# A change to a kernel

A Trainium2 kernel in raw Bass. Each change is traced through the code before it is run; then its result is given, and at the end why.

## The inputs

From the reference program:

~~~python
kernel_name = 'mk_hybrid_d1_jaxref_r8_9cba43'
~~~

The reference program's inputs, by name, type and shape:

~~~text
L0_attn_a_x: float32 [32, 256, 128]
L0_attn_a_Wq: float32 [128, 128]
L0_attn_a_Wk: float32 [128, 128]
L0_attn_a_Wv: float32 [128, 128]
L0_attn_a_Walpha: float32 [128, 16]
L0_attn_a_Wbeta: float32 [128, 16]
L0_attn_a_A_log: float32 [16]
L0_attn_a_dt_bias: float32 [16]
L0_attn_a_Wgate: float32 [128, 128]
L0_attn_a_Wout: float32 [128, 128]
L0_attn_a_rms_w: float32 [8]
L0_attn_b_W_qkv: float32 [128, 384]
L0_attn_b_W_q_lsr: float32 [16, 8, 32]
L0_attn_b_W_k_lsr: float32 [16, 8, 32]
L0_attn_b_lsr_core: float32 [16, 32]
L0_attn_b_W_o: float32 [128, 128]
L0_ffn_Wg: float32 [128, 8]
L0_ffn_W1: float32 [8, 128, 512]
L0_ffn_b1: float32 [8, 512]
L0_ffn_W2: float32 [8, 512, 128]
L0_ffn_b2: float32 [8, 128]
~~~

## The kernel

This version passes the check below. Parts that the changes do not touch are left out, as marked.

~~~python
import math
from contextlib import ExitStack
import concourse.bass as bass
from concourse import mybir
F32 = mybir.dt.float32
F16 = mybir.dt.float16
BF16 = mybir.dt.bfloat16
ALU = mybir.AluOpType
ACT = mybir.ActivationFunctionType
AX_X = mybir.AxisListType.X
P = 128
E = 128
H = 16
D = E // H
B = 32
T = 256
HG = 4
HL = H // HG
TC = 16
NC = T // TC
Q = 4
W = TC * B
SD = HL * D * D
LN_EPS = 1e-5
RMS_EPS = 1e-6
# ... lines 26 to 48 stand in the diff
    def get(self, name):
        self.all.append(self.stack.enter_context(self.nc.semaphore(name)))
        return self.all[-1]
    def release(self):
        with self.nc.Block() as block:
            @block.gpsimd
# ... lines 55 to 58 left out
def setup_masks(nc, ctx, ident, head_ones):
    masks = ctx.enter_context(nc.semaphore("masks"))
    with nc.Block() as block:
        @block.gpsimd
        def _(pool):
            pool.memset(ident[:, :], 0.0).then_inc(masks, 1)
            pool.memset(head_ones[:, :], 1.0).then_inc(masks, 1)
            pool.wait_ge(masks, 2)
            pool.affine_select(out=ident[:, :], in_=ident[:, :], compare_op=ALU.not_equal, fill=1.0, base=0,
                               pattern=[[-1, P]], channel_multiplier=1).then_inc(masks, 1)
            ho = head_ones[:, :].rearrange("p (h d) -> p h d", d=D)
# ... lines 70 to 74 left out
def scan(nc, ctx, A, ident, head_ones, bank):
    with ExitStack() as tmp:
        def sb(name, shape, dt=F32):
            return tmp.enter_context(nc.sbuf_tensor(name, shape, dt))
        def sem(name):
            return ctx.enter_context(nc.semaphore(name))
        ps_t, ps_k, ps_q, ps_v, ps_a, ps_g, ps_n, ps_o = bank
# ... lines 82 to 87 stand in the diff
        wk, wq, wv, wg, wab, wout = (sb(n, [P, E]) for n in ("wk", "wq", "wv", "wg", "wab", "wout"))
        rmsw = sb("rmsw", [P, 1])
        dt_bias = sb("dt_bias", [P, HL])
        a_log = sb("a_log", [P, HL])
        neg_a = sb("neg_a", [P, HL])
        xin = [sb(f"xin{p}", [P, Q, E]) for p in range(2)]
        xres = [sb(f"xres{p}", [P, Q, E]) for p in range(2)]
        x1 = [sb(f"x1_{p}", [P, Q, E]) for p in range(2)]
# ... lines 96 to 98 left out
        rstd = sb("rstd", [P, Q])
        xn = sb("xn", [P, Q, E])
        xT = sb("xT", [P, W])
        ksq, qsq, klog, qlog, krinv, qrinv, kE, qE, vE, aS = (
            sb(n, [P, W]) for n in ("ksq", "qsq", "klog", "qlog", "krinv", "qrinv", "kE", "qE", "vE", "aS"))
        vS = sb("vS", [P, W])
        kS, qS, gE = ([sb(f"{n}{p}", [P, W]) for p in range(2)] for n in ("kS", "qS", "gE"))
        gabs, gexp, gln, glog, gsig, gR = (sb(n, [P, W]) for n in ("gabs", "gexp", "gln", "glog", "gsig", "gR"))
        kabS = [sb(f"kabS{p}", [P, W]) for p in range(2)]
        (z, nz, nab, u, u2, urec, s1, s2, poly, zp, dtt, dlog, eb, eb1, mbeta) = (
            sb(n, [P, TC, HL]) for n in ("z", "nz", "nab", "u", "u2", "urec", "s1", "s2", "poly", "zp", "dtt",
                                         "dlog", "eb", "eb1", "mbeta"))
        polyb = sb("polyb", [P, TC, HL])
        alpha, mab = ([sb(f"{n}{p}", [P, TC, HL]) for p in range(2)] for n in ("alpha", "mab"))
        states = sb("states", [P, TC, SD])
        prod = [sb(f"prod{p}", [P, TC, HL * D, D + 1]) for p in range(2)]
# ... lines 115 to 117 left out
        sq = sb("sq", [P, TC, SD])
        osq = sb("osq", [P, W])
        olog, orinv, ounit, oE, og = (sb(n, [P, W]) for n in ("olog", "orinv", "ounit", "oE", "og"))
        consts = sem("consts")
# ... lines 122 to 125 left out
        x_in = [sem(f"x_in{p}") for p in range(2)]
        x_res = [sem(f"x_res{p}") for p in range(2)]
        x1_out = [sem(f"x1_out{p}") for p in range(2)]
        stats_seen = sem("stats_seen")
        prep_dve, post_dve, prep_act, post_act, prep_pe, post_pe, prep_pool, post_pool = (
# ... lines 131 to 136 stand in the diff
        def prep_at(names, c, name):
            return c * len(names) + names.index(name) + 1
        def wait(eng, s, value):
            if not (isinstance(value, int) and value <= 0):
                eng.wait_ge(s, value)
        def run_chunks(eng, chunk):
            for p in range(2):
                chunk(0, p)
            with eng.Fori(1, NC // 2 - 1) as i:
                for p in range(2):
                    chunk(i, p)
            for p in range(2):
                chunk(NC // 2 - 1, p)
        def ahead(i, p):
            if isinstance(i, int) and i == NC // 2 - 1 and p:
                return None
            return (i, 1) if p == 0 else (i + 1, 0)
        def behind(i, p):
            if isinstance(i, int) and i == 0 and p == 0:
                return None
            return (i - 1, 1) if p == 0 else (i, 0)
        xc = A["x"].rearrange("b (c q l) e -> c l b q e", q=Q, l=4)
        x1c = A["x1"].rearrange("b (c q l) e -> c l b q e", q=Q, l=4)
        block = tmp.enter_context(nc.Block())
        @block.sync
        def _(sp):
            for dst, src in ((wk, "Wk"), (wq, "Wq"), (wv, "Wv"), (wg, "Wgate"), (wout, "Wout")):
                sp.dma_start(dst[:, :], A[src]).then_inc(weights, 16)
# ... lines 165 to 171 left out
            sp.wait_ge(consts, 1)
            wabv = wab[:, :].rearrange("p (g r) -> p g r", g=HG)
            sp.dma_start(wabv[:, :, 0:HL], A["Walpha"].rearrange("e (g r) -> e g r", g=HG)).then_inc(weights, 16)
            sp.dma_start(wabv[:, :, HL:2 * HL], A["Wbeta"].rearrange("e (g r) -> e g r", g=HG)).then_inc(weights, 16)
            def load(i, p):
                c = 2 * i + p
                wait(sp, prep_dve, prep_at(PREP, c - 2, "xn3") if not (isinstance(c, int) and c < 2) else 0)
                for l in range(4):
                    sp.dma_start(xin[p][32 * l:32 * l + 32, :, :], xc[c, l]).then_inc(x_in[p], 16)
            def load_res(i, p):
                c = 2 * i + p
                wait(sp, post_pe, prep_at(POST_PE, c - 2, "out") if not (isinstance(c, int) and c < 2) else 0)
                for l in range(4):
                    sp.dma_start(xres[p][32 * l:32 * l + 32, :, :], xc[c, l]).then_inc(x_res[p], 16)
            def store(i, p):
                c = 2 * i + p
                sp.wait_ge(post_act, prep_at(POST_ACT, c, "x1"))
                for l in range(4):
                    sp.dma_start(x1c[c, l], x1[p][32 * l:32 * l + 32, :, :]).then_inc(x1_out[p], 16)
            load(0, 0)
            def chunk(i, p):
                if ahead(i, p):
                    load(*ahead(i, p))
                load_res(i, p)
                if behind(i, p):
                    store(*behind(i, p))
            run_chunks(sp, chunk)
            store(NC // 2 - 1, 1)
            for p in range(2):
                sp.wait_ge(x1_out[p], 64 * (NC // 2))
        @block.gpsimd
        def _(pool):
            pool.memset(wab[:, :], 0.0).then_inc(consts, 1)
            pool.memset(eps_ln[:, :], LN_EPS).then_inc(consts, 1)
            pool.memset(eps_rms[:, :], RMS_EPS).then_inc(consts, 1)
            pool.memset(one[:, :], 1.0).then_inc(consts, 1)
# ... lines 208 to 213 stand in the diff
                if name == "gate":
                    pool.wait_ge(prep_act, prep_at(PREP_ACT, c, "gate_rows"))
                    if not (isinstance(c, int) and c < 2):
# ... lines 217 to 223 stand in the diff
                                          .to_broadcast([P, TC * HL, D]), ALU.mult)
                elif name == "minus_alpha_beta":
                    pool.wait_ge(prep_act, prep_at(PREP_ACT, c, "alpha"))
                    ins = g.tensor_tensor(mab[p][:, :, :], alpha[p][:, :, :], mbeta[:, :, :], ALU.mult)
                else:
                    pool.wait_ge(prep_pool, prep_at(PREP_POOL, c, "minus_alpha_beta"))
                    ins = g.tensor_tensor(kabS[p][:, :].rearrange("p (th i) -> p th i", i=D),
                                          kS[p][:, :].rearrange("p (th i) -> p th i", i=D),
                                          mab[p][:, :, :].rearrange("p t h -> p (t h)").unsqueeze(2)
                                          .to_broadcast([P, TC * HL, D]), ALU.mult)
                ins.then_inc(prep_pool, 1)
            def post(name, i, p):
                c = 2 * i + p
                if name == "o_unit":
                    pool.wait_ge(post_act, prep_at(POST_ACT, c, "o_rinv"))
                    ins = nc.gpsimd.tensor_tensor(ounit[:, :], oE[:, :], orinv[:, :], ALU.mult)
                else:
                    pool.wait_ge(post_pool, prep_at(POST_POOL, c, "o_unit"))
                    if not (isinstance(c, int) and c == 0):
                        pool.wait_ge(post_pe, prep_at(POST_PE, c - 1, "out"))
                    ins = nc.gpsimd.tensor_tensor(og[:, :], ounit[:, :], gE[p][:, :], ALU.mult)
                ins.then_inc(post_pool, 1)
            for name in PREP_POOL:
                prep(name, 0, 0)
            def chunk(i, p):
                c = 2 * i + p
                for t in range(TC):
# ... lines 251 to 258 stand in the diff
                        states[:, t, :].rearrange("p (h i j) -> p h i j", h=HL, i=D),
                        qb.to_broadcast([P, HL, D, D]), ALU.mult).then_inc(sq_ready, 1)
                    if behind(i, p):
                        for name in POST_POOL:
                            if POST_POOL_STEP[name] == t:
                                post(name, *behind(i, p))
                    if ahead(i, p):
                        for name in PREP_POOL:
                            if PREP_POOL_STEP[name] == t:
                                prep(name, *ahead(i, p))
            run_chunks(pool, chunk)
            for name in POST_POOL:
                post(name, NC // 2 - 1, 1)
        @block.tensor
        def _(pe):
            pe.wait_ge(weights, 16 * (5 + H + 2 * HG + 2))
            def prep(i, p):
                c = 2 * i + p
                pe.wait_ge(prep_dve, prep_at(PREP, c, "xn3"))
                for q in range(Q):
# ... lines 279 to 313 stand in the diff
                    ins = nc.tensor.matmul(ps_o[:, P * q:P * q + P], og[:, P * q:P * q + P], wout_rms[:, :],
                                           start=False, stop=(q == Q - 1))
# ... lines 316 to 346 stand in the diff
            def prep(name, i, p):
                c = 2 * i + p
                def need(s, names, what):
                    act.wait_ge(s, prep_at(names, c, what))
                if name == "rstd_log":
                    need(prep_dve, PREP, "aggr3")
                    ins = nc.scalar.activation(lnv[:, :], mv[:, :, 1], ACT.Ln, bias=eps_ln[:, :])
                elif name == "rstd":
                    need(prep_act, PREP_ACT, "rstd_log")
                    ins = nc.scalar.activation(rstd[:, :], lnv[:, :], ACT.Exp, scale=-0.5)
                elif name == "xT":
                    need(prep_pe, PREP_PE, "xT")
                    ins = nc.scalar.activation(xT[:, :], ps_t[:, :], ACT.Copy)
                elif name == "k_sq":
                    need(prep_pe, PREP_PE, "k")
                    ins = nc.scalar.activation(ksq[:, :], ps_k[:, :], ACT.Square)
                elif name == "q_sq":
                    need(prep_pe, PREP_PE, "q")
                    ins = nc.scalar.activation(qsq[:, :], ps_q[:, :], ACT.Square)
                elif name == "v_rows":
                    need(prep_pe, PREP_PE, "v")
                    ins = nc.scalar.activation(vE[:, :], ps_v[:, :], ACT.Copy, scale=-1.0)
                elif name == "gate_abs":
                    need(prep_pe, PREP_PE, "g")
                    ins = nc.scalar.activation(gabs[:, :], ps_g[:, :], ACT.Abs)
                elif name == "gate_exp":
                    need(prep_act, PREP_ACT, "gate_abs")
                    ins = nc.scalar.activation(gexp[:, :], gabs[:, :], ACT.Exp, scale=-1.0)
                elif name == "gate_ln":
                    need(prep_act, PREP_ACT, "gate_exp")
                    ins = nc.scalar.activation(gln[:, :], gexp[:, :], ACT.Ln, bias=one[:, :])
                elif name == "gate_sig":
                    need(prep_dve, PREP, "gate_log")
# ... lines 380 to 389 stand in the diff
                    ins = nc.scalar.activation(dst[:, :], src[:, :], ACT.Exp, scale=-0.5, bias=bias[:, :])
                elif name == "u":
                    need(prep_dve, PREP, "minus_abs_z")
                    ins = nc.scalar.activation(u[:, :, :], nab[:, :, :], ACT.Exp)
                elif name == "beta_exp":
                    need(prep_dve, PREP, "ab_scan")
                    zb = aS[:, :].rearrange("p (t r) -> p t r", t=TC)[:, :, HL:2 * HL]
                    ins = nc.scalar.activation(eb[:, :, :], zb, ACT.Exp, scale=-1.0)
                elif name == "alpha":
                    need(prep_dve, PREP, "decay_log")
                    ins = nc.scalar.activation(alpha[p][:, :, :], dlog[:, :, :], ACT.Exp)
                ins.then_inc(prep_act, 1)
            def post(name, i, p):
                c = 2 * i + p
                if name == "o_sq":
                    act.wait_ge(post_dve, prep_at(POST, c, "o_rows"))
# ... lines 406 to 412 stand in the diff
                        act.wait_ge(x1_out[p], 64 * i)
                    ins = nc.scalar.activation(x1[p][:, :, :].rearrange("p q e -> p (q e)"), ps_o[:, :], ACT.Copy)
                else:
                    act.wait_ge(post_act, prep_at(POST_ACT, c, "o_log"))
                    ins = nc.scalar.activation(orinv[:, :], olog[:, :], ACT.Exp, scale=-0.5)
                ins.then_inc(post_act, 1)
            for name in PREP_ACT:
                prep(name, 0, 0)
            def chunk(i, p):
                c = 2 * i + p
                for t in range(TC):
                    wait(act, state_ready, c * TC + t)
                    if t == 0:
                        act.wait_ge(prep_act, prep_at(PREP_ACT, c, "alpha"))
                    for h in range(HL):
                        ins = nc.scalar.activation(decayed[:, 64 * h:64 * h + 64],
                                                   states[:, (t - 1) % TC, 64 * h:64 * h + 64],
                                                   ACT.Copy, scale=alpha[p][:, t, h:h + 1])
                    ins.then_inc(decay_ready, 1)
                    if behind(i, p):
                        for name in POST_ACT:
                            if POST_ACT_STEP[name] == t:
                                post(name, *behind(i, p))
                    if ahead(i, p):
                        for name in PREP_ACT:
                            if PREP_ACT_STEP[name] == t:
                                prep(name, *ahead(i, p))
            run_chunks(act, chunk)
            for name in POST_ACT:
# ... lines 442 to 448 stand in the diff
            nc.vector.tensor_scalar(wout_rms[:, :], wout[:, :], rmsw[:, 0:1], None, ALU.mult).then_inc(wout_ready, 1)
            dve.wait_ge(neg_a_ready, 1)
            def prep(name, i, p):
                c = 2 * i + p
                def need(what):
                    dve.wait_ge(prep_dve, prep_at(PREP, c, what))
                def act_did(what):
                    dve.wait_ge(prep_act, prep_at(PREP_ACT, c, what))
                def pe_did(what):
                    dve.wait_ge(prep_pe, prep_at(PREP_PE, c, what))
                aview = aS[:, :].rearrange("p (t r) -> p t r", t=TC)
                def hl(x):
                    return x.unsqueeze(1).to_broadcast([P, TC, HL])
# ... lines 462 to 467 left out
                elif name.startswith("aggr"):
                    q = int(name[4:])
                    need(f"stats{q}")
                    dve.sem_inc(stats_seen, 1)
                    ins = v.bn_aggr(mv[:, q, :], st[:, q, :])
                elif name.startswith("xn"):
                    q = int(name[2:])
                    act_did("rstd")
                    ins = v.tensor_scalar(xn[:, q, :], xin[p][:, q, :], mv[:, q, 0:1], rstd[:, q:q + 1],
                                          ALU.subtract, ALU.mult)
# ... lines 478 to 492 stand in the diff
                elif name == "minus_z":
                    need("z")
                    ins = v.tensor_scalar(nz[:, :, :], z[:, :, :], -1.0, None, ALU.mult)
                elif name == "minus_abs_z":
                    need("minus_z")
                    ins = v.tensor_tensor(nab[:, :, :], z[:, :, :], nz[:, :, :], ALU.min)
                elif name == "k_unit":
                    act_did("k_rinv")
                    ins = v.tensor_tensor(kE[:, :], ps_k[:, :], krinv[:, :], ALU.mult)
                elif name == "k_scan":
                    need("k_unit")
                    ins = v.transpose(kS[p][:, :], kE[:, :])
                elif name == "q_unit":
                    act_did("q_rinv")
                    ins = v.tensor_tensor(qE[:, :], ps_q[:, :], qrinv[:, :], ALU.mult)
                elif name == "q_scan":
                    need("q_unit")
                    if not (isinstance(c, int) and c < 2):
                        dve.wait_ge(sq_ready, (c - 1) * TC)
                    ins = v.transpose(qS[p][:, :], qE[:, :])
                elif name == "gate_log":
                    act_did("gate_ln")
                    ins = v.scalar_tensor_tensor(glog[:, :], ps_g[:, :], 0.0, gln[:, :], ALU.min, ALU.subtract)
                elif name == "beta_den":
                    act_did("beta_exp")
                    ins = v.tensor_scalar(eb1[:, :, :], eb[:, :, :], -1.0, -1.0, ALU.mult, ALU.add)
                elif name == "minus_beta":
                    need("beta_den")
                    ins = v.reciprocal(mbeta[:, :, :], eb1[:, :, :])
                elif name == "z_pos":
                    ins = v.tensor_scalar(zp[:, :, :], z[:, :, :], 0.0, None, ALU.max)
                elif name == "u_plus_2":
                    act_did("u")
                    ins = v.tensor_scalar(u2[:, :, :], u[:, :, :], 2.0, None, ALU.add)
                elif name == "u_rec":
                    need("u_plus_2")
                    ins = v.reciprocal(urec[:, :, :], u2[:, :, :])
                elif name == "s":
                    need("u_rec")
                    ins = v.tensor_tensor(s1[:, :, :], u[:, :, :], urec[:, :, :], ALU.mult)
                elif name == "s2":
                    need("s")
                    ins = v.tensor_tensor(s2[:, :, :], s1[:, :, :], s1[:, :, :], ALU.mult)
                elif name == "h15":
                    need("s2")
                    ins = v.tensor_scalar(poly[:, :, :], s2[:, :, :], 1.0 / 15, None, ALU.mult)
                elif name[0] == "h" and name[1:].isdigit():
                    n = int(name[1:])
                    need(f"h{n + 2}")
                    a, b = (poly, polyb) if (n // 2) % 2 == 0 else (polyb, poly)
                    ins = v.scalar_tensor_tensor(b[:, :, :], a[:, :, :], 1.0 / n, s2[:, :, :], ALU.add, ALU.mult)
                elif name == "log1p":
                    need("h3")
                    ins = v.scalar_tensor_tensor(poly[:, :, :], poly[:, :, :], 1.0, s1[:, :, :], ALU.add, ALU.mult)
                elif name == "dt":
                    need("log1p")
                    ins = v.scalar_tensor_tensor(dtt[:, :, :], poly[:, :, :], 2.0, zp[:, :, :], ALU.mult, ALU.add)
                elif name == "decay_log":
                    need("dt")
                    ins = v.tensor_tensor(dlog[:, :, :], dtt[:, :, :], hl(neg_a[:, :]), ALU.mult)
# ... lines 553 to 559 stand in the diff
            LINKS = 3
            def chunk(i, p):
                c = 2 * i + p
                def side(slot):
                    if behind(i, p):
                        for name in POST:
                            if POST_SLOT[name] == slot:
                                post(name, *behind(i, p))
                    if ahead(i, p):
                        for name in PREP:
                            if PREP_SLOT[name] == slot:
                                prep(name, *ahead(i, p))
                v = nc.vector
                for t in range(TC):
                    prev = states[:, (t - 1) % TC, :]
                    base = (c * TC + t) * LINKS
# ... lines 576 to 579 left out
                    wait(dve, state_ready, c * TC + t)
                    if t == 0:
                        dve.wait_ge(prep_pool, prep_at(PREP_POOL, c, "k_scaled"))
# ... lines 583 to 588 left out
                    side(4 * t + 1)
                    dve.wait_ge(chain, base + 2)
                    v.tensor_tensor(hij(outer[:, :]),
                                    delta[:, :].rearrange("p (h i) -> p h i", h=HL).unsqueeze(3)
                                    .to_broadcast([P, HL, D, D]), kt, ALU.mult).then_inc(chain, 1)
# ... lines 594 to 601 stand in the diff
            for name in POST:
                post(name, NC // 2 - 1, 1)
NX = 8
F = 512
FC = F // P
# ... lines 607 to 617 left out
SPLIT = 8.0
HSPLIT = 4.0
# ... lines 620 to 629 left out
        self.before = sb("before", [P, P], F16)
# ... lines 631 to 640 left out
def setup_experts(nc, ctx, tmp, block, A, X, ident, bank):
    def sb(name, shape, dt=F32):
        return tmp.enter_context(nc.sbuf_tensor(name, shape, dt))
    def sem(name):
        return ctx.enter_context(nc.semaphore(name))
# ... lines 646 to 651 left out
        sem(n) for n in ("small_in", "high", "low", "masked", "iotas", "copied", "turned"))
# ... lines 653 to 658 left out
    def _(pe):
        pe.wait_ge(small_in, 16 * 3)
        n = NX * (FC + 1)
        nc.tensor.transpose(bank[5][:, 0:n], biases[:, :], ident[0:n, 0:n]).then_inc(turned, 1)
# ... lines 663 to 680 left out
    def _(act):
# ... lines 682 to 684 left out
        for k, w in enumerate((X.w1, X.w2)):
            act.wait_ge(raw_in[k], 16)
            nc.scalar.activation(w[0][:, :, :, :].rearrange("p e c d -> p (e c d)"),
                                 raw[k][:, :, :].rearrange("p e f -> p (e f)"), ACT.Copy,
                                 scale=2.0 ** SPLIT).then_inc(high, 1)
# ... lines 690 to 716 left out
def ffn(nc, ctx, A, X, ident, bank, name, src, dst):
    with ExitStack() as tmp:
        def sb(n, shape, dt=F32):
            return tmp.enter_context(nc.sbuf_tensor(f"{name}_{n}", shape, dt))
        def sem(n):
            return own.get(f"{name}_{n}")
# ... lines 723 to 728 left out
        lnv, rstd = ([sb(f"{n}{p}", [P, Q]) for p in range(2)] for n in ("lnv", "rstd"))
        xT = [sb(f"xT{p}", [P, W]) for p in range(2)]
# ... lines 731 to 755 left out
        (eps_set, aggr, rstd_s, xnr, xTp, xTr, logits, L_cp, route, ex_s, sums,
         xT_ps, x_high, x_low, h_ps, h_relu, h_high, h_low, y_ps, yT_s, yR_ps, ys_s, halved, added) = (
            sem(n) for n in ("eps_set", "aggregated", "rstd", "normed", "xT_in_psum", "xT_ready", "logits", "logits_kept",
# ... lines 759 to 767 left out
        fetched, scattered, before = X.fetched, X.scattered, 32 * (NB // AHEAD) * X.calls
# ... lines 769 to 771 left out
        dstt = dst.rearrange("b t e -> (b t) e").rearrange("(g q p) e -> g p q e", q=Q, p=P)
# ... lines 773 to 795 left out
        def last_group(i, p):
            return isinstance(i, int) and i == NG // 2 - 1 and p == 1
        def early(x):
            return isinstance(x, int) and x < 2
        @block.sync
        def _(sp):
            parts = len(x_part)
            for k in range(parts):
                sp.dma_start(x_all[:, NT // parts * k:NT // parts * (k + 1), :],
                             src.rearrange("b t e -> (b t) e").rearrange("(k n p) e -> k p n e", k=parts, p=P)[k]
# ... lines 806 to 848 left out
        def _(pe):
            def turn_tokens(i, p):
# ... lines 851 to 854 left out
                for q in range(Q):
                    ins = nc.tensor.transpose(bank[6 * p][:, P * q:P * q + P], xn[p][:, q, :], ident[:, :])
                ins.then_inc(xTp, 1)
            def logits_of(i, p):
# ... lines 859 to 862 left out
                for q in range(Q):
                    ins = nc.tensor.matmul(bank[1 + p][:, NX * q:NX * q + NX], xT[p][:, P * q:P * q + P], X.wgate[:, :],
# ... lines 865 to 876 left out
            def find(i, p):
                u = 2 * i + p
                pe.wait_ge(rowed, u + 1)
                for q in range(TQ):
                    ins = nc.tensor.matmul(bank[5][:, 0:2 * NA], isb[p][:, q, :], isa[p][:, q, :, :].rearrange("p a n -> p (a n)"),
                                           start=(isinstance(u, int) and u == 0 and q == 0),
                                           stop=(isinstance(u, int) and u == 2 * NT // TQ - 1 and q == TQ - 1))
# ... lines 884 to 889 left out
            def expert(j):
                return pe.value_load(blki[0:1, j:j + 1] if isinstance(j, int) else blki[0:1, bass.ds(j, 1)],
# ... lines 892 to 947 left out
        def _(act):
            nc.scalar.preload_act_table_set("natural_log_exp_and_others")
            act.wait_ge(eps_set, 2)
            def norm(i, p):
                g = 2 * i + p
                act.wait_ge(aggr, g + 1)
                nc.scalar.activation(lnv[p][:, :], mv[p][:, :, 1], ACT.Ln, bias=eps[:, :]).then_inc(rstd_s, 1)
                act.wait_ge(rstd_s, 2 * g + 1)
                nc.scalar.activation(rstd[p][:, :], lnv[p][:, :], ACT.Exp, scale=-0.5).then_inc(rstd_s, 1)
            def copy(i, p):
# ... lines 958 to 961 left out
                nc.scalar.activation(xT[p][:, :], bank[6 * p][:, :], ACT.Copy).then_inc(xTr, 1)
# ... lines 963 to 972 left out
            def rows(i, p):
                act.wait_ge(onehots, 2 * i + p + 1)
                nc.scalar.activation(isa[p][:, :, 1, :], isa[p][:, :, 0, :], ACT.Copy, scale=X.row[:, :]).then_inc(rowed, 1)
# ... lines 976 to 983 left out
            def relu(i, p):
# ... lines 985 to 989 left out
                for c in range(FC):
                    act.wait_ge(h_ps, FC * j + c // 2 * 2 + 2)
                    nc.scalar.activation(h32[b][:, c, :], bank[2 + 2 * b + c // 2][:, BS * (c % 2):BS * (c % 2) + BS],
                                         ACT.Relu, bias=X.b1[:, bass.ds(e, 1), c],
                                         scale=2.0 ** (HSPLIT - SPLIT)).then_inc(h_relu, 1)
            def y_out(i, p):
# ... lines 996 to 1001 left out
                nc.scalar.activation(yT[b][:, :], bank[6 + b][:, 0:BS], ACT.Identity, bias=X.b2[:, bass.ds(e, 1)],
                                     scale=2.0 ** (-HSPLIT - SPLIT)).then_inc(yT_s, 1)
# ... lines 1004 to 1182 left out
TB = T // P
# ... lines 1184 to 1189 left out
        self.wq = [sb(f"wq_{n}", [P, HG, P], F16) for n in "hl"]
        self.wk = [sb(f"wk_{n}", [P, HG, P], F16) for n in "hl"]
        self.wv = [sb(f"wv_{n}", [P, P], F16) for n in "hl"]
# ... lines 1193 to 1200 left out
def setup_attention(nc, ctx, tmp, block, A, X, ident, head_ones, bank):
    def sb(name, shape, dt=F32):
        return tmp.enter_context(nc.sbuf_tensor(name, shape, dt))
    def sem(name):
        return ctx.enter_context(nc.semaphore(name))
# ... lines 1206 to 1208 left out
    core = sb("core", [P, DL])
# ... lines 1210 to 1240 left out
    def _(pe):
# ... lines 1242 to 1244 left out
        nc.tensor.transpose(bank[2][:, 0:P], wqkv[:, 0:P], ident[:, :]).then_inc(pe_steps, 1)
# ... lines 1246 to 1271 left out
        for w, src in ((X.wq, wqf[:, :]), (X.wk, wqkv[:, P:2 * P])):
# ... lines 1273 to 1307 left out
PS_X = dict(q01=0, q23=1, k01=1, k23=1, v=1)
def attention(nc, ctx, A, X, ident, bank, src, dst):
    with ExitStack() as tmp:
        def sb(n, shape, dt=F32):
            return tmp.enter_context(nc.sbuf_tensor(f"att_{n}", shape, dt))
        def sem(n):
            return own.get(f"att_{n}")
# ... lines 1315 to 1322 left out
        lnv, rstd = (sb(n, [P, TB]) for n in ("lnv", "rstd"))
# ... lines 1324 to 1449 left out
        def _(pe):
# ... lines 1451 to 1461 left out
            def proj(name, i, p):
                b = NBUF * i + p
                three = ((0, xh), (0, xl), (1, xh))
                ps = ps_x[PS_X[name]]
# ... lines 1466 to 1486 left out
            def s_pass(i, p, h):
# ... lines 1488 to 1494 left out
                ps = ps_s[h % 2]
# ... lines 1496 to 1602 left out
        def _(act):
# ... lines 1604 to 1606 left out
            def front(name, i, p):
# ... lines 1608 to 1611 left out
                elif name == "rstd":
                    act.wait_ge(front_act, at(FRONT_ACT, b, "rstd_log"))
# ... lines 1614 to 1620 left out
            def proj(name, i, p):
# ... lines 1622 to 1625 left out
                ps = ps_x[PS_X[name]]
# ... lines 1627 to 1635 left out
            def exps(i, p, h):
# ... lines 1637 to 1640 left out
                a(p32[:, h % RP, :], ps_st[h % 2][:, 0:SW], ACT.Exp, scale=2.0 ** (-2 * AS)).then_inc(exp_done, 1)
                if not (under(b, 1) and h < RP):
                    act.wait_ge(pv_done, b * H + h - RP + 1)
                a(ph[:, h % RP, :], ps_st[h % 2][:, 0:SW], ACT.Exp, scale=2.0 ** (-2 * AS)).then_inc(high_done, 1)
# ... lines 1645 to 1672 left out
        def _(dve):
# ... lines 1674 to 1676 left out
            def front(name, i, p):
# ... lines 1678 to 1686 left out
                elif name.startswith("xn"):
                    dve.wait_ge(front_act, at(FRONT_ACT, b, "rstd"))
# ... lines 1689 to 1694 left out
            def proj(name, i, p):
                b = NBUF * i + p
                dve.wait_ge(proj_act, at(PROJ, b, name))
                ps = ps_x[PS_X[name]]
# ... lines 1699 to 1807 left out
def build(nc, A):
    with ExitStack() as ctx:
        def sb(name, shape, dt=F32):
            return ctx.enter_context(nc.sbuf_tensor(name, shape, dt))
        def sem(name):
            return ctx.enter_context(nc.semaphore(name))
        bank = [ctx.enter_context(nc.psum_tensor(f"bank{k}", [P, 512], F32)) for k in range(8)]
        ident = sb("ident", [P, P])
        head_ones = sb("head_ones", [P, P])
# ... lines 1817 to 1850 left out
~~~

## The check

Each version is built for the chip and then run in the instruction-level simulator with its race detector on. The run must end, and the outputs must be finite and agree with the reference within bounds. A version can fail by a data race, a semaphore race, a deadlock, NaN or inf, wrong values, a read of memory that it has not written, or a refusal by the build. The simulator fills memory that was never written with NaN and refuses most reads of bytes that still belong to an earlier tile.

## Change 1, to the kernel above

~~~diff
--- before.py
+++ after.py
@@ -26,23 +26,24 @@
 LOG_SHIFT = 20
 PREP_SLOT = dict(
     stats0=0, stats1=1, stats2=2, stats3=3, aggr0=4, aggr1=5, aggr2=6, aggr3=7, xn0=12, xn1=13, xn2=14, xn3=15,
-    v_scan=27, gate_log=31, k_clamp=29, q_clamp=33, ab_scan=37, z=38, minus_z=39, minus_abs_z=40, k_unit=36,
-    k_scan=42, q_unit=43, q_scan=44, beta_den=45, minus_beta=46, z_pos=41, u_plus_2=47,
-    u_rec=48, s=49, s2=50, h15=51, h13=52, h11=53, h9=54, h7=55, h5=56, h3=57, log1p=58, dt=59, decay_log=60)
+    ab_scan=24, z=25, minus_z=26, minus_abs_z=27, z_pos=29, v_scan=32, u_plus_2=33, u_rec=34, beta_den=35, minus_beta=36,
+    s=37, s2=38, h15=39, h13=41, h11=42, h9=43, k_unit=44, h7=45, h5=46, h3=47, k_scan=48, log1p=49, dt=50,
+    decay_log=51, gate_log=52, q_unit=56, q_scan=60)
 PREP = sorted(PREP_SLOT, key=PREP_SLOT.get)
 POST = ["o_rows"]
-POST_SLOT = dict(o_rows=17)
-PREP_ACT_STEP = dict(rstd_log=1, rstd=2, xT=3, k_sq=4, q_sq=5, v_rows=5, gate_abs=6, gate_exp=6, gate_ln=7,
-                     k_log=8, k_rinv=8, gate_sig=9, gate_rows=9, q_log=10, q_rinv=10, beta_exp=11, u=11, alpha=15)
+POST_SLOT = dict(o_rows=16)
+PREP_ACT_STEP = dict(rstd_log=2, rstd=2, xT=4, k_sq=5, q_sq=6, u=7, beta_exp=7, v_rows=7, k_relu=8, k_log=9, k_rinv=10,
+                     gate_abs=10, gate_exp=11, q_relu=11, gate_ln=12, q_log=12, q_rinv=13, alpha=13, gate_sig=14, gate_rows=15)
 PREP_ACT = list(PREP_ACT_STEP)
-POST_ACT_STEP = dict(o_sq=5, o_log=7, o_rinv=7, x1=13)
+POST_ACT_STEP = dict(o_sq=5, o_log=8, o_rinv=9, x1=14)
 POST_ACT = list(POST_ACT_STEP)
-PREP_POOL_STEP = dict(gate=10, beta_v=12, minus_alpha_beta=15, k_scaled=15)
+PREP_POOL_STEP = dict(beta_v=11, minus_alpha_beta=14, k_scaled=14, gate=15)
 PREP_POOL = list(PREP_POOL_STEP)
-POST_POOL_STEP = dict(o_unit=8, o_gated=9)
+POST_POOL_STEP = dict(o_unit=9, o_gated=10)
 POST_POOL = list(POST_POOL_STEP)
-PREP_PE = ["xT", "k", "q", "v", "g", "k_norm", "q_norm", "ab"]
-POST_PE = ["o_sum", "o_norm", "out"]
+PREP_PE = ["xT", "k", "q", "ab", "v", "g", "k_norm", "q_norm"]
+POST_PE = ["o_norm", "out"]
+OQ = 4
 class Semaphores:
     def __init__(self, nc):
         self.nc, self.stack, self.all = nc, ExitStack(), []
@@ -82,6 +83,7 @@
         eps_ln = sb("eps_ln", [P, 1])
         eps_rms = sb("eps_rms", [P, 1])
         one = sb("one", [P, 1])
+        floor, minus_floor = sb("floor", [P, 1]), sb("minus_floor", [P, 1])
         wout_rms = sb("wout_rms", [P, E])
         k_bias = sb("k_bias", [P, 1])
         q_bias = sb("q_bias", [P, 1])
@@ -131,6 +133,7 @@
             sem(n) for n in ("prep_dve", "post_dve", "prep_act", "post_act", "prep_pe", "post_pe",
                              "prep_pool", "post_pool"))
         chain = sem("chain")
+        o_sums = sem("o_sums")
         state_ready = sem("state_ready")
         decay_ready = sem("decay_ready")
         sq_ready = sem("sq_ready")
@@ -208,6 +211,8 @@
             pool.memset(k_bias[:, :], 0.5 * LOG_SHIFT * math.log(2.0)).then_inc(consts, 1)
             pool.memset(q_bias[:, :], 0.5 * LOG_SHIFT * math.log(2.0) - 0.5 * math.log(D)).then_inc(consts, 1)
             pool.memset(states[:, TC - 1, :], 0.0).then_inc(consts, 1)
+            pool.memset(floor[:, :], 1e-24 * float(2 ** LOG_SHIFT)).then_inc(consts, 1)
+            pool.memset(minus_floor[:, :], -1e-24).then_inc(consts, 1)
             def prep(name, i, p):
                 c = 2 * i + p
                 g = nc.gpsimd
@@ -217,7 +222,8 @@
                         pool.wait_ge(post_pool, prep_at(POST_POOL, c - 2, "o_gated"))
                     ins = g.tensor_tensor(gE[p][:, :], gR[:, :], gsig[:, :], ALU.mult)
                 elif name == "beta_v":
-                    pool.wait_ge(prep_dve, prep_at(PREP, c, "minus_beta"))
+                    pool.wait_ge(prep_dve, max(prep_at(PREP, c, "minus_beta"), prep_at(PREP, c, "v_scan"))
+                                 if isinstance(c, int) else prep_at(PREP, c, "minus_beta"))
                     ins = g.tensor_tensor(prod[p][:, :, :, D].rearrange("p t (h i) -> p (t h) i", i=D),
                                           vS[:, :].rearrange("p (th i) -> p th i", i=D),
                                           mbeta[:, :, :].rearrange("p t h -> p (t h)").unsqueeze(2)
@@ -251,8 +257,8 @@
                     pool.wait_ge(state_ready, c * TC + t + 1)
                     if t == 0:
                         pool.wait_ge(prep_dve, prep_at(PREP, c, "q_scan"))
-                        if behind(i, p):
-                            pool.wait_ge(post_pe, prep_at(POST_PE, c - 1, "o_sum"))
+                    if t % (TC // OQ) == 0 and behind(i, p):
+                        pool.wait_ge(o_sums, OQ * (c - 1) + t // (TC // OQ) + 1)
                     qb = qS[p][:, 32 * t:32 * t + 32].rearrange("p (h j) -> p h j", h=HL).unsqueeze(2)
                     nc.gpsimd.tensor_tensor(
                         sq[:, t, :].rearrange("p (h i j) -> p h i j", h=HL, i=D),
@@ -279,35 +285,41 @@
                     ins = nc.tensor.transpose(ps_t[:, P * q:P * q + P], xn[:, q, :], ident[:, :])
                 ins.then_inc(prep_pe, 1)
                 pe.wait_ge(prep_act, prep_at(PREP_ACT, c, "xT"))
-                for w, ps in ((wk, ps_k), (wq, ps_q), (wv, ps_v), (wg, ps_g)):
+                for w, ps in ((wk, ps_k), (wq, ps_q), (wab, ps_t)):
                     nc.tensor.matmul(ps[:, :], w[:, :], xT[:, :], start=True, stop=True).then_inc(prep_pe, 1)
-            def norms(i, p):
+            def gates(i, p):
+                for w, ps in ((wv, ps_v), (wg, ps_g)):
+                    nc.tensor.matmul(ps[:, :], w[:, :], xT[:, :], start=True, stop=True).then_inc(prep_pe, 1)
+            def k_norm(i, p):
                 c = 2 * i + p
                 pe.wait_ge(prep_act, prep_at(PREP_ACT, c, "k_sq"))
+                if behind(i, p):
+                    pe.wait_ge(prep_act, prep_at(PREP_ACT, c - 1, "q_relu"))
                 nc.tensor.matmul(ps_n[:, :], head_ones[:, :], ksq[:, :], start=True, stop=True).then_inc(prep_pe, 1)
-                pe.wait_ge(prep_act, prep_at(PREP_ACT, c, "q_sq"))
-                nc.tensor.matmul(ps_t[:, :], head_ones[:, :], qsq[:, :], start=True, stop=True).then_inc(prep_pe, 1)
-            def prep_ab(i, p):
+            def q_norm(i, p):
                 c = 2 * i + p
-                nc.tensor.matmul(ps_a[:, :], wab[:, :], xT[:, :], start=True, stop=True).then_inc(prep_pe, 1)
-            def o_sum(i, p):
+                pe.wait_ge(prep_act, prep_at(PREP_ACT, c, "k_relu"))
+                nc.tensor.matmul(ps_n[:, :], head_ones[:, :], qsq[:, :], start=True, stop=True).then_inc(prep_pe, 1)
+            def o_sum(i, p, n):
                 c = 2 * i + p
-                pe.wait_ge(sq_ready, (c + 1) * TC)
-                pe.wait_ge(prep_dve, prep_at(PREP, c, "ab_scan"))
-                sv = sq[:, :, :].rearrange("p t (hi j) -> p (t hi) j", j=D)
+                w = TC // OQ
+                if n == 0 and behind(i, p):
+                    pe.wait_ge(post_dve, c)
+                pe.wait_ge(sq_ready, c * TC + (n + 1) * w)
+                sv = sq[:, n * w:(n + 1) * w, :].rearrange("p t (hi j) -> p (t hi) j", j=D)
                 for j in range(D):
-                    ins = nc.tensor.matmul(ps_a[:, :], ident[:, :], sv[:, :, j], start=(j == 0), stop=(j == D - 1))
-                ins.then_inc(post_pe, 1)
+                    ins = nc.tensor.matmul(ps_a[:, P * n:P * n + P], ident[:, :], sv[:, :, j],
+                                           start=(j == 0), stop=(j == D - 1))
+                ins.then_inc(o_sums, 1)
             def o_norm(i, p):
                 c = 2 * i + p
                 pe.wait_ge(post_act, prep_at(POST_ACT, c, "o_sq"))
-                nc.tensor.matmul(ps_a[:, :], head_ones[:, :], osq[:, :], start=True, stop=True).then_inc(post_pe, 1)
+                nc.tensor.matmul(ps_o[:, :], head_ones[:, :], osq[:, :], start=True, stop=True).then_inc(post_pe, 1)
             def out_proj(i, p):
                 c = 2 * i + p
                 pe.wait_ge(post_pool, prep_at(POST_POOL, c, "o_gated"))
+                pe.wait_ge(post_act, prep_at(POST_ACT, c, "o_log"))
                 pe.wait_ge(x_res[p], 64 * (i + 1))
-                if not (isinstance(c, int) and c == 0):
-                    pe.wait_ge(post_act, prep_at(POST_ACT, c - 1, "x1"))
                 nc.tensor.matmul(ps_o[:, :], ident[:, :], xres[p][:, :, :].rearrange("p q e -> p (q e)"),
                                  start=True, stop=False)
                 for q in range(Q):
@@ -316,31 +328,36 @@
                 ins.then_inc(post_pe, 1)
             pe.wait_ge(wout_ready, 1)
             prep(0, 0)
-            norms(0, 0)
-            prep_ab(0, 0)
+            gates(0, 0)
+            k_norm(0, 0)
+            q_norm(0, 0)
             def chunk(i, p):
                 if behind(i, p):
-                    o_sum(*behind(i, p))
+                    o_sum(*behind(i, p), OQ - 1)
                 if ahead(i, p):
                     prep(*ahead(i, p))
                 if behind(i, p):
-                    o_norm(*behind(i, p))
+                    bi, bp = behind(i, p)
+                    if not (isinstance(i, int) and i == 0):
+                        pe.wait_ge(post_act, prep_at(POST_ACT, 2 * bi + bp - 1, "x1"))
+                    o_norm(bi, bp)
                 if ahead(i, p):
-                    norms(*ahead(i, p))
-                if behind(i, p):
-                    bi, bp = behind(i, p)
-                    pe.wait_ge(post_act, prep_at(POST_ACT, 2 * bi + bp, "o_log"))
-                if ahead(i, p):
-                    prep_ab(*ahead(i, p))
+                    gates(*ahead(i, p))
+                    k_norm(*ahead(i, p))
+                    q_norm(*ahead(i, p))
+                o_sum(i, p, 0)
+                o_sum(i, p, 1)
                 if behind(i, p):
                     out_proj(*behind(i, p))
+                o_sum(i, p, 2)
             run_chunks(pe, chunk)
-            o_sum(NC // 2 - 1, 1)
+            o_sum(NC // 2 - 1, 1, OQ - 1)
+            pe.wait_ge(post_act, prep_at(POST_ACT, NC - 2, "x1"))
             o_norm(NC // 2 - 1, 1)
             out_proj(NC // 2 - 1, 1)
         @block.scalar
         def _(act):
-            act.wait_ge(consts, 7)
+            act.wait_ge(consts, 9)
             act.wait_ge(weights, 16 * (5 + H + 2 * HG + 2))
             nc.scalar.preload_act_table_set("natural_log_exp_and_others")
             nc.scalar.activation(neg_a[:, :], a_log[:, :], ACT.Exp).then_inc(neg_a_exp, 1)
@@ -380,10 +397,14 @@
                     ins = nc.scalar.activation(gsig[:, :], glog[:, :], ACT.Exp)
                 elif name == "gate_rows":
                     ins = nc.scalar.activation(gR[:, :], ps_g[:, :], ACT.Copy)
+                elif name in ("k_relu", "q_relu"):
+                    need(prep_pe, PREP_PE, name[0] + "_norm")
+                    dst = ksq if name[0] == "k" else qsq
+                    ins = nc.scalar.activation(dst[:, :], ps_n[:, :], ACT.Relu, bias=minus_floor[:, :])
                 elif name in ("k_log", "q_log"):
-                    need(prep_dve, PREP, name[0] + "_clamp")
+                    need(prep_act, PREP_ACT, name[0] + "_relu")
                     src, dst = (ksq, klog) if name[0] == "k" else (qsq, qlog)
-                    ins = nc.scalar.activation(dst[:, :], src[:, :], ACT.Ln, scale=float(2 ** LOG_SHIFT))
+                    ins = nc.scalar.activation(dst[:, :], src[:, :], ACT.Ln, scale=float(2 ** LOG_SHIFT), bias=floor[:, :])
                 elif name in ("k_rinv", "q_rinv"):
                     need(prep_act, PREP_ACT, name[0] + "_log")
                     src, dst, bias = (klog, krinv, k_bias) if name[0] == "k" else (qlog, qrinv, q_bias)
@@ -406,7 +427,7 @@
                     ins = nc.scalar.activation(osq[:, :], oE[:, :], ACT.Square)
                 elif name == "o_log":
                     act.wait_ge(post_pe, prep_at(POST_PE, c, "o_norm"))
-                    ins = nc.scalar.activation(olog[:, :], ps_a[:, :], ACT.Ln, scale=1.0 / D, bias=eps_rms[:, :])
+                    ins = nc.scalar.activation(olog[:, :], ps_o[:, :], ACT.Ln, scale=1.0 / D, bias=eps_rms[:, :])
                 elif name == "x1":
                     act.wait_ge(post_pe, prep_at(POST_PE, c, "out"))
                     if not (isinstance(c, int) and c < 2):
@@ -442,7 +463,7 @@
                 post(name, NC // 2 - 1, 1)
         @block.vector
         def _(dve):
-            dve.wait_ge(consts, 7)
+            dve.wait_ge(consts, 9)
             dve.wait_ge(weights, 16 * (5 + H + 2 * HG + 2))
             dve.wait_ge(neg_a_exp, 1)
             nc.vector.tensor_scalar(neg_a[:, :], neg_a[:, :], -1.0, None, ALU.mult).then_inc(neg_a_ready, 1)
@@ -478,15 +499,9 @@
                 elif name == "v_scan":
                     act_did("v_rows")
                     ins = v.transpose(vS[:, :], vE[:, :])
-                elif name == "k_clamp":
-                    pe_did("k_norm")
-                    ins = v.tensor_scalar(ksq[:, :], ps_n[:, :], 1e-24, None, ALU.max)
-                elif name == "q_clamp":
-                    pe_did("q_norm")
-                    ins = v.tensor_scalar(qsq[:, :], ps_t[:, :], 1e-24, None, ALU.max)
                 elif name == "ab_scan":
                     pe_did("ab")
-                    ins = v.transpose(aS[:, :], ps_a[:, :])
+                    ins = v.transpose(aS[:, :], ps_t[:, :])
                 elif name == "z":
                     need("ab_scan")
                     ins = v.tensor_tensor(z[:, :, :], aview[:, :, 0:HL], hl(dt_bias[:, :]), ALU.add)
@@ -553,7 +568,7 @@
                 ins.then_inc(prep_dve, 1)
             def post(name, i, p):
                 c = 2 * i + p
-                dve.wait_ge(post_pe, prep_at(POST_PE, c, "o_sum"))
+                dve.wait_ge(o_sums, OQ * (c + 1))
                 nc.vector.transpose(oE[:, :], ps_a[:, :]).then_inc(post_dve, 1)
             for name in PREP:
                 prep(name, 0, 0)
@@ -594,8 +609,8 @@
                     side(4 * t + 2)
                     dve.wait_ge(chain, base + 3)
                     dve.wait_ge(decay_ready, c * TC + t + 1)
-                    if behind(i, p):
-                        dve.wait_ge(sq_ready, (c - 1) * TC + t + 1)
+                    if behind(i, p) and t % (TC // OQ) == 0:
+                        dve.wait_ge(sq_ready, (c - 1) * TC + t + TC // OQ)
                     v.tensor_tensor(states[:, t, :], decayed[:, :], outer[:, :], ALU.add).then_inc(state_ready, 1)
                     side(4 * t + 3)
             run_chunks(dve, chunk)
~~~

### Trace

1. Hunks, in order.
- Tables: new slots and steps. `k_clamp`, `q_clamp` go; `k_relu`, `q_relu` come. PREP_PE puts "ab" fourth, POST_PE loses "o_sum", OQ=4.
- New tiles `floor`, `minus_floor`; new semaphore `o_sums`; two memsets, so `consts` reaches 9.
- `beta_v` wait. Pool's `sq` guard moves to `o_sums`.
- PE: ab goes to `ps_t`, both norms to `ps_n`, `o_sum` is quartered into `ps_a`, `o_norm` goes to `ps_o`, new chunk order.
- ACT: Relu steps, Ln with bias `floor`, `o_log` reads `ps_o`.
- DVE: `ab_scan` reads `ps_t`, `o_rows` waits on `o_sums`, `sq_ready` guard every fourth step.

2. Constants and values. Memsets on `consts`: 4+3+2=9, matching both waits. ln(2^20·relu(x−1e-24)+2^20·1e-24) equals ln(2^20·max(x,1e-24)). ACT reading PSUM and writing SBUF is legal; `ident` times a [128,128] strided view gives 128 columns per quarter.

3. Prologue. Engines run their lists in order, so is every dependency earlier in its list? PE issues xT,k,q,ab,v,g,k_norm,q_norm, matching PREP_PE. ACT `u` needs `minus_abs_z` (27), which needs only ab. `v_scan` (32) needs `v_rows`, after `u` and `beta_exp`, both fed by slots up to 27. `k_unit` needs `k_rinv`; `gate_log` (52) needs `gate_ln`; `q_unit` (56) needs `q_rinv`, which precedes `alpha` (needs 51). `gate_sig` needs 52. No cycle forms.

4. Steady state in chunk c. The DVE add of step t follows slot 4t+2 and needs ACT decay t, which needs the add of t−1. ACT items of step s follow decay s and must finish before decay s+1. So an ACT item at step s may need slots up to 4s+6; a DVE slot needs ACT steps no later than its own.
- ACT needs: `rstd_log` (2) needs slot 7; `xT` (4) needs 15 through PE; `u` (7) needs 27; `alpha` (13) needs 51; `gate_sig` (14) needs 52; `o_sq` (5) needs 16. All within bound.
- DVE needs: slot 12 `rstd` (2); 24 `xT` (4); 32, 33, 35 step 7; 44 step 10; 52 step 12; 56 step 13. All met.
- PE chain: o_sum(c−1,3), prep, o_norm (`o_sq`, 5), gates (feeds `v_rows`, 7), k_norm (feeds `k_relu`, 8), q_norm (feeds `q_relu`, 11), o_sum(c,0) needs `sq_ready` c·16+4, o_sum(c,1) c·16+8, out_proj needs `o_gated` (Pool 10, from `o_rinv` 9) and feeds `x1` (14), o_sum(c,2) needs c·16+12. Every producer precedes its consumer.

5. `o_sums` counts. Chunk 0 gives 1,2,3; chunk 1 opens with 4. Pool in chunk 1 waits 1,2,3,4 at t=0,4,8,12, each the quarter about to be overwritten. Chunk 7 waits 25..28; chunk 15 waits 57..60. `o_rows` of chunk c waits 4(c+1), finally 64 from the tail `o_sum`. One engine increments, and the Trainium skill, "TensorE: Matmul & The Clock Gate", states matmuls complete in program order. The DVE guard at t=4 in chunk 1 waits 8, covering old reads of states 4..7.

6. `ps_a`. Does `start=True` of quarter n harm quarter n−1? The Trainium skill, "PSUM — Partial Sum Buffer", states it clears bits, not data, and the earlier group is complete. Can quarter 0 overwrite before `o_rows` of c−1 reads? `pe.wait_ge(post_dve, c)` closes that.

7. `ps_t`. The ab matmul follows `wait(prep_act,"xT")`, so ACT has read. The next transposes wait on `xn3` of c+1, later on `prep_dve` than `ab_scan` of c. ACT `xT` and DVE `ab_scan` are separated by the PE write.

8. `ps_n`, `ps_o`. k_norm waits on `q_relu` of c−1, q_norm on `k_relu`, which comes after `q_sq` on `prep_act`. In chunk 0, `k_norm(0,1)` has `behind(0,1)` true and waits for chunk 0's `q_relu`. o_norm waits on `x1` of the previous chunk; with i=0, p=1 the behind chunk is 0 and needs none; i=1, p=0 waits for `x1` of chunk 0. out_proj waits on `o_log`. These close.

9. Gates. `ps_v`: `v_rows` of c precedes `xT` of c+1. `ps_g`: `gate_rows` likewise; `gate_log` precedes `xn3`. ACT `gate_rows` follows the wait on `gate_log` in `gate_sig`. `xT` SBUF is rewritten by ACT for c+1 after `q_relu` of c waited for q_norm, later than gates. `ps_k`, `ps_q`: `k_unit`, `q_unit` precede the next `xn3`, and follow `k_sq`, `q_sq` through the rinv waits.

10. Pool readers against later writers. In chunk c, Pool prepares c+1: `beta_v` (11) reads `vS`, `mbeta`; `minus_alpha_beta` (14) reads `mbeta`. DVE waits at t=0 of c+1 for `k_scaled`, before the next `v_scan` and `minus_beta`. `v_scan` (32) precedes `minus_beta` (36), so the dynamic branch of the wait suffices.

11. `gate` changes place. It was first in PREP_POOL, so the `k_scaled` wait covered it; now it is last (step 15). It reads `gR`, `gsig` for c+1. The next writes are ACT `gate_sig`, `gate_rows` for c+2 at steps 14, 15 of chunk c+1. What orders them? For c+1≥1, ACT `x1` of c at step 14 (posts precede preps) waits on `out`, which waited on Pool `o_gated` at step 10 of c+1, issued after `gate`. A second chain: the DVE guard at chunk c+1 waits only on `sq_ready` of chunk c. For the prologue `gate` of chunk 0, chunk 0 has no behind work. ACT `gate_sig` for chunk 1 depends on DVE and PE; PE's `o_sum(0,0)` comes after q_norm, and no printed PE increment follows it in chunk 0 except `o_sums`, which only Pool reads before chunk 1. DVE `q_scan` skips its wait for c<2. DVE's only printed Pool wait in chunk 0 is `k_scaled`, value 3, while `gate` is value 4. Lines 576 to 579 and 583 to 588 are left out. On the printed lines, no chain leads from Pool's `gate` (chunk 0) to ACT's writes of `gsig` and `gR` for chunk 1.

12. The reader of `gE[p]`. `o_gated` waits only on `o_unit`; `gate` is many Pool instructions earlier except at the end, where `gate` of chunk 15 is a whole chunk earlier. Both are on one engine, as before the change, and the order comes through the wait of `o_unit` on `o_rinv`, which follows `sq_ready` and `o_sums`.

13. Weighing. Counts, banks and values close, and no cycle appears. The open item is step 11: a write-after-read on `gsig` and `gR` between Pool's prologue `gate` and ACT steps 14 and 15 of chunk 0, unordered on every schedule by the printed waits, though far apart in time. The detector is expected to report it as a data race; an unseen DVE wait on Pool remains the one way out.

Verdict before the run: it fails with a data race (chance of passing: 30 in 100).

### Result

The version failed with a data race.

~~~text
RaceCondition: Single-core race (core 0)
WRITE(gsig) without proper synchronization with prior op READ(gsig) which is Pool instruction #24, but this WRITE is only synchronized with Pool instructions through #23.
Prior Instruction I-329 :  PL TensorTensor wait:S[prep_act]>=20 out=[dt.float32@gE0_set:[[512, 128], [1, 512]]] in=[dt.float32@gR_set:[[512, 128], [1, 512]], dt.float32@gsig_set:[[512, 128], [1, 512]]] op=AluOpType.mult  update:S[prep_pool]++1
Current Instruction I-1445 : ACT Activation wait:S[prep_dve]>=76 out=[dt.float32@gsig_set:[[512, 128], [1, 512]]] in=[dt.float32@glog_set:[[512, 128], [1, 512]], 0, 1, 0] func=ActivationFunctionType.Exp  update:S[prep_act]++1
~~~

## Trying a fix

Step 11 found it: Pool #24, waiting `prep_act` 20 (`gate_rows`), is chunk 0's `gate`; the write waiting `prep_dve` 76 is chunk 1's `gate_sig`. Coverage through #23 matches `k_scaled`. ACT must itself wait for the preceding `gate`, which also protects the following `gR` write.

~~~diff
--- before.py
+++ after.py
@@ -395,4 +395,6 @@
                 elif name == "gate_sig":
                     need(prep_dve, PREP, "gate_log")
+                    if behind(i, p):
+                        act.wait_ge(prep_pool, prep_at(PREP_POOL, c - 1, "gate"))
                     ins = nc.scalar.activation(gsig[:, :], glog[:, :], ACT.Exp)
                 elif name == "gate_rows":
~~~

For chunk c the new wait asks for 4c on `prep_pool`, exactly the count after `gate` of chunk c-1; chunk 0 skips it. That orders the `gsig` write directly and the `gR` write by ACT's order. That `gate` needs only earlier ACT work and an earlier `o_gated`, so no cycle appears. `gE` reads stay ordered through `sq_ready`, `o_sums` and `o_rinv`. The remaining risk is a second fault hidden behind this one in the large reordering. Chance of passing: 85 in 100.

The patched version passed the check.

The pass confirms that one more wait on Pool orders both writes; the patched version was not run on a chip. The patch cures the fault: ACT can no longer begin chunk 1's `gate_sig` before chunk 0's `gate` has read, and for later chunks the `x1` chain already implied that order. "needs only earlier ACT work and an earlier `o_gated`" names only the waits of `gate` itself: Pool's order also puts the wait of `beta_v` on DVE before it and, after chunk 0's `gate`, waits on `state_ready`. None of these needs the `gate_sig` that waits, so there is still no cycle. "ACT must itself wait" is too strong: a DVE wait for that `gate` before `gate_log` would order the write too.

## Why change 1 failed

The rule comes from the message: a write needs proper synchronization with an earlier read of the same bytes by another engine. Before the change `gate` was first in PREP_POOL and `k_scaled` fourth, so DVE's wait for `k_scaled` covered `gate` too, and ACT inherited that order through `gate_log`.

The Trainium skill, "Trainium Architecture — The Big Picture", calls unsynchronized concurrent access to the same memory a real hazard. Here the write comes fourteen steps later, so whether a chip run corrupts `gE` is not settled (not run).

The trace in hindsight. Step 11 decided it, with the right pair and the right values, 3 against 4. It left open a further wait on Pool in the left-out DVE lines; the message settles that none of them orders this write after `gate`. Its words that only Pool reads `o_sums` before chunk 1 are false: Pool's wait stands under `behind(i, p)`, so no engine waits on `o_sums` in chunk 0, and the conclusion is unchanged. Its chain for later chunks through `o_gated` and `x1` was not tested, since the repair's wait applies to every chunk after 0. The `gR` write it also named follows the added wait in the patched version. Step 12 is false where it says that `o_gated` waits only on `o_unit`: for every chunk after 0 it also waits on `post_pe` for `out` of the chunk before. Its exception "at the end" is false too: every `gate` is issued at least a whole chunk before its `o_gated`. Neither slip touches the fault.

To carry over. When a change reorders a list whose positions give semaphore values, check for each wait on that semaphore which entries it used to cover and no longer does. Trace the first chunk separately, since chains through the previous chunk's work do not exist there.
